# A change to a kernel

A Trainium2 kernel in raw Bass. Each change is traced through the code before it is run; then its result is given, and at the end why.

## The inputs

The reference program's inputs, by name, type and shape:

~~~text
x: float32 [8, 256, 512]
ctx_2048: float32 [8, 256, 512]
mask_BxS2_ff1: float32 [8, 256]
L0_xattn_Wq: float32 [512, 512]
L0_xattn_bq: float32 [512]
L0_xattn_Wk: float32 [512, 512]
L0_xattn_bk: float32 [512]
L0_xattn_Wv: float32 [512, 512]
L0_xattn_bv: float32 [512]
L0_xattn_Wqf: float32 [64, 32]
L0_xattn_Wkf: float32 [64, 32]
L0_xattn_Wo: float32 [512, 512]
L0_xattn_bo: float32 [512]
L0_ffn_w_gate: float32 [2048, 512]
L0_ffn_w_up: float32 [2048, 512]
L0_ffn_w_down: float32 [512, 2048]
L0_ffn_subln_weight: float32 [2048]
~~~

## The kernel

This version passes the check below. Parts that the changes do not touch are left out, as marked.

~~~python
from contextlib import ExitStack
from itertools import groupby
import numpy as np
import concourse.bass as bass
from concourse import mybir
from concourse.alu_op_type import AluOpType as ALU
ACT = mybir.ActivationFunctionType
F32 = mybir.dt.float32
F32R = mybir.dt.float32r
BF16 = mybir.dt.bfloat16
AX_X = mybir.AxisListType.X
P = 128
NB = 8
T = 256
H = 512
KC = H // P
NP = 8
FI = 2048
HF = FI // 2
VW = 66
VP = 68
NT = NB * T // P
WARM = 13
TERNARY_AFTER = ((2, "keys"), (3, "values"), (5, "kv"))
Y_ON_DVE = (0, 1, 2, 3, 4, 6, 8, 10, 11, 15, 16, 17, 18, 19, 21, 22, 23, 24, 26, 28, 30)
YK_ON_DVE = (1, 3, 4, 5, 6, 8, 10, 11, 12, 14, 15, 16, 17, 18, 19, 20, 22, 23, 25, 26, 28, 30)
YB_ON_ACT = (1, 3, 9, 13, 16, 17, 18, 19, 20, 21, 22, 25, 27, 28, 29)
HIGH_BANKS = (27, 29, 31)
HALVED = (14, 15)
FLOW = (
    "X0@6 V0.4 X1@7 V4.8 V8.12 L1 V12.18 W0.0@6 W0.1@7 Q0@0123 V18.24 A0@0123 K7 P6 F7 X2@5 S0@4 P7 X3@4 S1@5 W1.0@6 W1.1@7",
    "G0.0 Q1 U0.0 A1 G0.1 U0.1 G1.0 S2 U1.0 L2 X4 X5 G1.1 U1.1 W2.0 W2.1 S3 G2.0",
    "U2.0 Q2 G2.1 U2.1 L3 D0 A2 G3.0 U3.0 D1 X6 G3.1 U3.1 X7 S4 S5 W3.0 D2@3 W3.1",
    "G4.0 L4 U4.0 Q3 G4.1 U4.1 A3 G5.0 U5.0 X8 G5.1 D3 X9 S6 U5.1 S7 W4.1 D4@3 W4.0",
    "G6.0 Q4 U6.0 G6.1 A4 U6.1 D5 G7.0 U7.0 L5 X10 S8 X11 G7.1 U7.1 S9 W5.1 D6 L6",
    "W5.0 G8.0 Q5 U8.0 A5 G8.1 U8.1 D7 G9.0 X12 U9.0 G9.1 S10 X13 U9.1 S11 W6.0 D8@1 W6.1",
    "G10.0 Q6 L7 U10.0 A6 G10.1 U10.1 X14 X15 G11.0 S12 U11.0 W7.0 G11.1 S13 U11.1 W7.1",
    "G12.0 U12.0 Q7 D9@1 A7 G12.1 U12.1 D10 S14 S15 G13.0 U13.0 G13.1 U13.1 G14.0 U14.0 G14.1 U14.1 G15.0 U15.0 G15.1 U15.1 D11@3 D12 D13@0 D14@1 D15@45",
)
MAGIC = 12582912.0
COST = {
    "pe": {"kT#.#.#.#": 0.1135, "v#.#.#.#": 0.2285, "kf#.#.#.#": 0.027, "kv#.#.#.#": 0.06, "qT#.#.#.#": 0.117, "qf#.#.#.#": 0.0535,
           "pr#.#.#": 0.229, "at#.#.#.#.#": 0.055, "G#.#": 0.2157, "G#.#.#.#": 0.2157, "U#.#": 0.2157, "U#.#.#.#": 0.2157, "D#.#": 0.2157,
           "xT#.#": 0.109},
    "act": {
        "R#": 0.91, "RR#": 0.96, "Wk.hi#": 0.54, "Wo.hi#": 0.96, "Wq.hi#": 0.96, "Wv.hi#": 0.54, "ctx#.hi#": 0.95,
        "kT#.#.all": 0.36,  "kv#.#": 0.2, "oT#.#.hi": 0.49, "dy#.#": 0.49, "dr#.#": 0.49,
        "qT#.#.all": 0.36, "qf#.#.rows": 0.48, "w#.#.abs": 1.91, "w#.#.fma": 1.99, "xT#.hi": 0.48, "xq#.m": 0.71,
        "yk#": 1.15, "zz#": 1.05,
    },
    "dve": {
        "Wk.lo#": 0.61, "Wo.lo#": 1.16, "Wq.lo#": 1.14, "Wv.lo#": 0.67, "Y#": 1.13, "Z#": 1.14, "am#": 0.6, "ctx#.lo#": 1.13,
        "dt#.#": 0.62, "du#.#": 0.62, "kf#.#.rows": 0.65,
        "ln#.#.agg": 0.09, "ln#.#.bst": 0.6, "oT#.#.lo": 0.6, "on#.#": 0.6, "sx#": 0.12,
        "sy#": 0.08, "v#.#.rows": 0.61, "w#.#.min": 1.14, "w#.#.tern": 0.6, "w#.mean": 0.06, "w#.scale": 0.14, "w#.sum": 0.07, "x#.#": 0.6,
        "xT#.lo": 0.6, "xm#": 0.46, "xn#": 0.46, "xq#.b": 0.33, "y#": 0.66, "y#.#": 0.39, "yb#": 0.6, "yk#": 0.72, "ym#": 1.13,
        "zeros": 0.24,
    },
    "pool": {
        "CW": 0.25, "Y#": 2.33, "c#": 0.22, "cc#": 0.1, "cm#": 0.03, "crs#": 0.18, "kk#": 0.1, "kvh#": 1.5, "kvl#": 1.52,
        "ln#.#.rstd": 0.53, "ln#.#.var": 0.1, "mx#": 0.29, "ones": 0.09, "rs#": 0.47, "so#": 0.16, "ss#": 0.11, "sx#": 0.25, "sxi#": 0.2,
# ... lines 62 to 64 left out
LAND = {"xqT#": 2.5, "yqT#": 4.3, "yqT#.#": 3.2}
SLACK = 0.1
URGENT = {}
HOLDS = ("Y", "xbo")
HELD = ("kk", "xn", "xm", "yb", "yk")
def kind(name):
    return "".join("#" if d else "".join(g) for d, g in groupby(name, str.isdigit))
class Plan:
    def __init__(self):
        self.steps = []
        self.index = {}
    def add(self, lane, name, cost, waits, fn, dma=None):
        waits = [w for w in waits if w]
        assert name not in self.index, name
        self.index[name] = len(self.steps)
        self.steps.append((lane, name, cost, waits, fn, dma))
        return name
    def queues(self):
# ... lines 83 to 87 left out
        for i, (lane, _, _, waits, _, _) in enumerate(self.steps):
# ... lines 89 to 93 left out
        busy = [COST.get(s[0], {}).get(kind(s[1]), s[2]) for s in self.steps]
        late = [0.2 if s[0] == "pe" else 0.17 for s in self.steps]
        need = [1e9] * n
        t = 0.0
        for i in lanes["pe"]:
            need[i] = t
            t += busy[i]
        level = [i for i in range(n) if not missing[i]]
        before = list(missing)
# ... lines 103 to 114 left out
        free = {lane: 1.9 if lane == "act" else 0.0 for lane in lanes}
# ... lines 116 to 118 left out
        for _ in range(n):
# ... lines 120 to 142 left out
            if dma is None:
                free[lane] = t + busy[i]
                end = t + busy[i] + late[i]
                if lane == "pool" and name.startswith(HOLDS):
                    held = (t, t + busy[i])
            elif kind(name) in LAND:
                free[lane] = t + 0.47
                end = t + LAND[kind(name)]
            else:
                free[lane] = t + 0.47
                moved = max(moved, t + 1.0) + cost
                end = moved + 1.1
            for u in users[i]:
                missing[u] -= 1
                due[u] = max(due[u], end - (0.08 if self.steps[u][0] == lane != "pe" and dma is None else 0.0))
                if not missing[u] and self.steps[u][0] != "pe":
                    open_[self.steps[u][0]].append(u)
        return out
    def emit(self, nc, block, sems, dma_sems):
        order = self.queues()
        wanted = {w for s in self.steps for w in s[3]}
        at = {}
        for lane, q in order.items():
            count = 0
            for i in q:
                _, name, _, _, _, dma = self.steps[i]
                if dma is None:
                    if name in wanted:
                        count += 1
                        at[name] = (sems[lane], count)
        issued = {}
        for lane, q in order.items():
            for i in q:
                _, name, _, _, _, dma = self.steps[i]
                if dma is not None:
                    issued[dma] = issued.get(dma, 0) + 16
                    at[name] = (dma_sems[dma], issued[dma])
        def run(lane, eng):
            seen = {}
            for i in order.get(lane, []):
                _, name, _, waits, fn, dma = self.steps[i]
                need = {}
                for w in waits:
                    s, v = at[w]
                    if need.get(s, (0, None))[0] < v:
                        need[s] = (v, w)
                for s, (v, _) in need.items():
                    if seen.get(s, 0) < v:
                        eng.wait_ge(s, v)
                        seen[s] = v
                last = fn(eng)
                if dma is not None:
                    last.then_inc(dma_sems[dma], 16)
                elif name in at:
                    last.then_inc(sems[lane], 1)
        block.tensor(lambda e: run("pe", e))
        block.scalar(lambda e: run("act", e))
        block.vector(lambda e: run("dve", e))
        block.gpsimd(lambda e: run("pool", e))
        def sync(e):
            run("sp", e)
            e.wait_ge(dma_sems["out"], issued["out"])
        block.sync(sync)
def xattn_bitffn_kernel(nc, x_d, ctx_d, wk_d, wv_d, wq_d, wo_d, feat_d, small_d, bv_d, bo_d, g_d, wg_d, wu_d, wd_d, out_d):
    pl = Plan()
    add = pl.add
    dma_names = ["xqT0", "xqT1", "xqT2", "yqT0", "yqT1", "yqT2", "yqT3"] + [f"yqH{i}.{hh}" for i in HALVED for hh in range(2)]
    with ExitStack() as es:
        def sb(name, shape, dt):
            return es.enter_context(nc.sbuf_tensor(name, shape, dt))
        ps = es.enter_context(nc.psum_tensor("ps", [P, 8, 512], F32))
        small = sb("small", [P, 152], F32)
        eye, bq, bk, mask = small[:, 0:128], small[:, 128:132], small[:, 132:136], small[:, 136:152]
        kvc = sb("kvc", [P, NB, NP, 33], F32)
        cm = sb("cm", [P, 4], F32)
        wsum = sb("wsum", [P, 12], F32)
        wst = sb("wst", [P, 16], F32)
        st = sb("st", [P, 2, NT, 6], F32)
        mv = sb("mv", [P, 2, NT, 2], F32)
        lnv = sb("lnv", [P, 2, NT], F32)
        rstd = sb("rstd", [P, 2, NT], F32)
        tk = sb("tk", [P, 18, NT], F32)
        AM, SXI, SX, SX3, CC, C2, S0, S1, SS, VE, RS, CRS, M0, M1, MX, SYI, SO, KK = range(18)
        sy = sb("sy", [P, NT], F32)
        es.enter_context(nc.sbuf_tensor("pad352", [P, 88], F32, side="right"))
        fkr = es.enter_context(nc.sbuf_tensor("fkr", [P, 384], F32, side="right"))
        with ExitStack() as queries:
            wqh = queries.enter_context(nc.sbuf_tensor("wqh", [P, KC, H], F32R, side="right"))
            wql = queries.enter_context(nc.sbuf_tensor("wql", [P, KC, H], F32R, side="right"))
        yqTq = es.enter_context(nc.sbuf_tensor("yqTq", [P, 16, P], BF16, side="right"))
        es.enter_context(nc.sbuf_tensor("kept", [P, 3072], F32, side="right"))
        woh = sb("woh", [P, KC, H], F32R)
        wol = sb("wol", [P, KC, H], F32R)
        with ExitStack() as keys_place:
            kT = keys_place.enter_context(nc.sbuf_tensor("kT", [P, 1024], F32))
        qoh = sb("qoh", [P, 1024], F32R)
        qol = sb("qol", [P, 1024], F32R)
        tern = [sb(n, [P, 4 * FI], BF16) for n in ("tg", "tu", "td")]
        g_b = sb("g_b", [P, FI], F32)
        bo_b = sb("bo_b", [P, H], F32)
        xs = sb("xs", [P, NT, H], F32)
        xn = sb("xn", [P, 2, H], F32)
        top = es.enter_context(ExitStack())
        with ExitStack() as upper:
            kT_last = upper.enter_context(nc.sbuf_tensor("kT_last", [P, 1024], F32))
            qT = upper.enter_context(nc.sbuf_tensor("qT", [P, 1024], F32))
            upper.enter_context(nc.sbuf_tensor("low1", [P, 1024], F32))
            rows_of = upper.enter_context(nc.sbuf_tensor("rows_of", [P, 2, H], F32))
        aph = top.enter_context(nc.sbuf_tensor("aph", [P, 2048], F32R))
        apl = top.enter_context(nc.sbuf_tensor("apl", [P, 2048], F32R))
        with ExitStack() as early:
            def sbk(name, shape, dt):
                return early.enter_context(nc.sbuf_tensor(name, shape, dt))
# ... lines 256 to 262 left out
        def sbt(name, shape, dt):
            return top.enter_context(nc.sbuf_tensor(name, shape, dt))
        qf = sbt("qf", [P, 2048], F32)
        rb = sbt("rb", [P, HF], F32)
        zb = sbt("zb", [P, 3, HF], F32)
        xq32 = sbt("xq32", [P, H], F32)
        xqb = sbt("xqb", [P, H], BF16)
        xqT = sbt("xqT", [P, 3, KC, P], BF16)
        yqb = sbt("yqb", [P, FI], BF16)
        yqT2 = sbt("yqT", [P, 2, 16, P], BF16)
        top.close()
        yqTe = sb("yqTe", [P, 2, 16, P], BF16)
        rbe = sb("rbe", [P, HF], F32)
        zbe = sb("zbe", [P, HF], F32)
        LATE = NT - 3
        zuser = {}
        for u in range(2 * NT):
            zuser[u] = u % 3 if u < 2 * NT - 6 else {26: 2, 27: 3, 28: 0, 29: 1, 30: 2, 31: 3}[u]
        def zbuf(u):
            z = zuser[u]
            before = [w for w in range(u) if zuser[w] == z]
            return zbe[:, :] if z == 3 else zb[:, z, :], before[-1] if before else None
        def yqT(i):
            return yqTq[:, :, :] if i == NT - 1 else yqTe[:, i - LATE, :, :] if i in (LATE, LATE + 1) else yqT2[:, i % 2, :, :]
        def f32(ap):
            return ap.bitcast(F32)
        def dma(name, mb, waits, out, in_, sem):
            if sem not in dma_names:
                dma_names.append(sem)
            return add("sp", name, 2.9 * mb, waits, lambda e: e.dma_start(out, in_), sem)
        def mm(name, cost, waits, out, lhsT, rhs, start, stop):
            return add("pe", name, cost, waits, lambda e: e.matmul(out, lhsT, rhs, start=start, stop=stop))
        def act(name, cost, waits, out, in_, func, **kw):
            return add("act", name, cost, waits, lambda e: e.activation(out, in_, func, **kw))
        def tt(lane, name, cost, waits, out, a, b, op):
            return add(lane, name, cost, waits, lambda e: e.tensor_tensor(out, a, b, op))
        def ts(lane, name, cost, waits, out, a, s1, s2, op0, op1):
            return add(lane, name, cost, waits, lambda e: e.tensor_scalar(out, a, s1, s2, op0, op1))
        def stt(name, cost, waits, out, a, s, b, op0, op1):
            return add("dve", name, cost, waits, lambda e: e.scalar_tensor_tensor(out, a, s, b, op0, op1))
        def recip(name, cost, waits, out, a):
            return add("dve", name, cost, waits, lambda e: e.reciprocal(out, a))
        def products(tag, cost, waits, out, left, right, first=True, last=True):
            (lh, ll), (rh, rl) = left, right
            mm(tag + ".0", cost, waits, out, lh, rh, first, False)
            mm(tag + ".1", cost, [], out, lh, rl, False, False)
            return mm(tag + ".2", cost, [], out, ll, rh, False, last)
        add("pool", "cm0", 0.05, [], lambda e: e.memset(cm[:, 0:1], MAGIC))
        add("pool", "cm2", 0.05, [], lambda e: e.memset(cm[:, 2:3], -MAGIC))
        add("pool", "cm3", 0.05, [], lambda e: e.memset(cm[:, 3:4], 1e-8))
        add("pool", "cm1", 0.05, [], lambda e: e.memset(cm[:, 1:2], -0.5))
        act("table", 0.2, ["cm3"], wst[:, 13:14], cm[:, 3:4], ACT.Abs_reciprocal_sqrt)
        add("pool", "ones", 0.2, [], lambda e: e.memset(vt[:, :, :, :].rearrange("p a b (c d) -> p a b c d", c=2)[:, :, :, :, 32:34], 1.0))
        slot = [xs[:, 4 * s:4 * s + 4, :].rearrange("p a b -> p (a b)") for s in range(4)]
        slot_user = [[], [], [], []]
        def load_slot(name, s, src):
            return dma(name, 1.0, slot_user[s], slot[s], src, f"slot{s}")
        def split(tag, s, n, hi, lo, loads, war=()):
            w = FI // n
            slot_user[s] = []
            for h in range(n):
                c = slice(w * h, w * h + w)
                waits = [loads[h % len(loads)], *war]
                hh = act(f"{tag}.hi{h}", 0.06 + w * 8.7e-4, waits, hi[:, c], slot[s][:, c], ACT.Copy)
                slot_user[s].append(tt("dve", f"{tag}.lo{h}", 0.07 + w * 1.04e-3, [hh] + waits, lo[:, c], slot[s][:, c], f32(hi[:, c]), ALU.subtract))
            return slot_user[s]
        def flat(t):
            return t[:, :, :].rearrange("p a b -> p (a b)")
        bank_user = {b: [] for b in range(8)}
        listed = []
        open_banks = set()
        turn = [0]
        end1 = f"kv{NB - 1}.7.1.1"
        def ctx_load(b, n=1):
            w = KC * T // n
            for h in range(n):
                c = slice(w * h, w * h + w)
                dma(f"ctx{b}.in{h}", 0.5 / n, ctx_lo[b - 2] if b > 1 else [], craw[:, b % 2, c], ctx_d[b][:, c], f"ctx{b % 2}.{h}")
        def ctx_split(b, n=1):
            war = [f"v{b - 2}.1.3.2"] if b > 1 else []
            w = KC * T // n
            ctx_lo[b] = []
            for h in range(n):
                o = slice(w * h, w * h + w)
                c = slice(1024 * (b % 2) + w * h, 1024 * (b % 2) + w * h + w)
                act(f"ctx{b}.hi{h}", 0.06 + w * 8.7e-4, [f"ctx{b}.in{h}"] + war, aph[:, c], craw[:, b % 2, o], ACT.Copy)
                ctx_lo[b].append(tt("dve", f"ctx{b}.lo{h}", 0.07 + w * 1.04e-3, [f"ctx{b}.in{h}", f"ctx{b}.hi{h}"] + war, apl[:, c], craw[:, b % 2, o], f32(aph[:, c]), ALU.subtract))
        ctx_lo = {}
        cw = [slice(H * c, H * c + H) for c in range(KC)]
        def load_piece(c):
            dma(f"Wk.in{c}", 0.25, [], slot[0][:, cw[c]], wk_d[:, cw[c]], f"Wk{c}")
        def load_values(c):
            dma(f"Wv.in{c}", 0.25, [], slot[1][:, cw[c]], wv_d[:, cw[c]], f"Wv{c}")
        ctx_load(0, 4)
        for c in range(KC):
            load_piece(c)
        dma("small", 0.1, [], small[:, :], small_d, "small")
        dma("feat", 0.2, [], fkr[:, :], feat_d[:, 0:384], "feat")
        for c in range(KC):
# ... lines 362 to 368 left out
        Wq_lo = split("Wq", 2, 2, flat(wqh), flat(wql), ["Wq"])
        dma("g", 1.0, [], g_b[:, :], g_d, "g")
        raw_d = [wg_d, wu_d, wd_d]
        chunk_slot = [3, 0, 1, 2]
        def ternary_load(w):
            for c in range(4):
                s = chunk_slot[c]
                ld = load_slot(f"w{w}.{c}", s, raw_d[w][:, c * 2048:c * 2048 + 2048])
                act(f"w{w}.{c}.abs", 1.85, [ld], tern[w][:, c * 2048:c * 2048 + 2048], slot[s], ACT.Abs, accum_out=wsum[:, 4 * w + c:4 * w + c + 1])
        def ternary(w, b):
            q = 4 * w
            add("dve", f"w{w}.sum", 0.07, [f"w{w}.{c}.abs" for c in range(4)],
                lambda e: e.tensor_reduce(wst[:, q:q + 1], wsum[:, q:q + 4], AX_X, ALU.add))
            total = ps[:, b, 511:512]
            mm(f"w{w}.all", 0.25, [f"w{w}.sum", "ones"] + bank_user[b], total, wst[:, q:q + 1].broadcast_to((P, P)), vt[:, 0, 0, 32:33], True, True)
            bank_user[b] = [ts("dve", f"w{w}.mean", 0.1, [f"w{w}.all"], wst[:, q + 2:q + 3], total, 1.0 / (FI * H), 1e-5, ALU.mult, ALU.max)]
            recip(f"w{w}.scale", 0.07, [f"w{w}.mean"], wst[:, q + 3:q + 4], wst[:, q + 2:q + 3])
            for c in range(4):
# ... lines 387 to 392 left out
        def means(b, stage):
            if (b, stage) in TERNARY_AFTER:
                w = TERNARY_AFTER.index((b, stage))
                ternary(w, {"keys": 4, "kv": 2, "values": 6}[stage])
                if w < 2:
                    ternary_load(w + 1)
                else:
                    ts("pool", "CW", 0.3, ["w0.mean", "w1.mean"], CW, Mg, Mg, Mu, ALU.mult, ALU.mult)
                    load_slot("Wo", 3, wo_d)
                    for n in range(6):
                        dma(f"x{n}", 0.5, slot_user[n // 2], xs[:, 2 * n:2 * n + 2, :], x_d[n], f"x{n}")
                    ln1(0)
        Mg, Mu, Md = wst[:, 2:3], wst[:, 6:7], wst[:, 10:11]
        CW = wst[:, 12:13]
        def kT_of(b):
            return kT_last if b == NB - 1 else kT
        def qT_of(a):
            return qT if a else xn[:, :, :].rearrange("p t c -> p (t c)")
        def keys(b):
# ... lines 412 to 422 left out
            for oq, kc in order:
                waits = [ctx_lo[b][kc * len(ctx_lo[b]) // KC], Wk_lo[kc]]
                if kc == 0 and oq % 2 == 0:
                    waits += bank_user[banks[oq]]
                ws = slice(P * oq, P * oq + P)
                cs = slice(c0 + T * kc, c0 + T * kc + T)
# ... lines 429 to 432 left out
        def values(b, t):
# ... lines 434 to 436 left out
            for kc in range(KC):
                cs = slice(c0 + T * kc + P * t, c0 + T * kc + P * t + P)
                for z in range(3):
                    def call(kc=kc, cs=cs, z=z):
                        waits = [Wv_lo[kc]] + ctx_lo[b] + (bank_user[4 + t] if kc == z == 0 else [])
                        left, right = apl if z == 2 else aph, wol if z == 1 else woh
                        last = kc == KC - 1 and z == 2
                        (open_banks.remove if last else open_banks.add)(4 + t)
                        k = mm(f"v{b}.{t}.{kc}.{z}", 0.23, waits, out, left[:, cs], right[:, kc, :], kc == z == 0, last)
                        if last:
                            dst = vt[:, (2 * b + t) % 4, :, :].rearrange("p a (c d) -> p a c d", c=2)[:, :, :, 0:32]
                            src = out.rearrange("p (a c d) -> p a c d", a=NP, c=2)
                            bvv = bv_b[:, :].rearrange("p (a c d) -> p a c d", a=NP, c=2)
                            bank_user[4 + t] = [tt("dve", f"v{b}.{t}.rows", 0.62, [k, "bv", "ones"], dst, src, bvv, ALU.add)]
                    calls.append(call)
            return calls
        def features(b):
            for t in range(2):
                i = 2 * b + t
                for q in range(4):
                    for r in range(4):
                        for c in range(2):
                            waits = [f"kT{b}.{q}.all", "feat"] + (bank_user[r] if t == q == c == 0 else [])
                            o = T * q + P * t + 64 * c
                            left, right = kT_of(b)[32 * r:32 * r + 32, o:o + 64], fkr[32 * r:32 * r + 32, 64 * r:64 * r + 64]
                            out = ps[64 * c:64 * c + 64, r, 256 * t + 64 * q:256 * t + 64 * q + 64]
                            add("pe", f"kf{i}.{q}.{r}.{c}", 0.015, waits, lambda e, out=out, left=left, right=right, at=(32 * r, 64 * c): e.matmul(out, left, right, start=True, stop=True, tile_position=at))
            for r in range(4):
                dst = kp[:, :, 256 * r:256 * r + 256]
# ... lines 466 to 468 left out
                bank_user[r] = [stt(f"kf{b}.{r}.rows", 0.65, ready, dst, src, 0.0, on, ALU.max, ALU.mult)]
        def head(pr, hd):
            return 8 * (pr // 4) + 4 * hd + pr % 4
        def kv(b):
            calls = []
            base = 6 if b == NB - 1 else 0
            for half in range(2):
                for pr in range(4 * half, 4 * half + 4):
                    for t in range(2):
                        for c in range(2):
                            def call(half=half, pr=pr, t=t, c=c):
                                i = 2 * b + t
                                waits = [f"kf{b}.{r}.rows" for r in range(4)] + [f"v{b}.{t}.rows"] + (bank_user[base + half] if pr % 4 == t == c == 0 else [])
                                h = head(pr, c)
                                o = 256 * (h % 4) + 64 * (h // 4)
                                out = ps[64 * c:64 * c + 64, base + half, 33 * (pr % 4):33 * (pr % 4) + 33]
                                left, right = kp[:, t, o:o + 64], vt[:, i % 4, h // 2, 34 * (h % 2):34 * (h % 2) + 33]
                                k = add("pe", f"kv{b}.{pr}.{t}.{c}", 0.06, waits, lambda e: e.matmul(out, left, right, start=t == 0, stop=t == 1, tile_position=(0, 64 * c)))
                                if pr % 4 == 3 and t == 1 and c == 1:
                                    src = ps[:, base + half, 0:132].rearrange("p (c d) -> p c d", c=4)
                                    bank_user[base + half] = [act(f"kv{b}.{half}", 0.3, [f"kv{b}.{pr}.1.{z}" for z in range(2)], kvc[:, b, 4 * half:4 * half + 4, :], src, ACT.Copy)]
                            calls.append(call)
            return calls
        def bank():
            if listed:
                b = listed.pop(0)
            else:
                b = 4 + turn[0] % 4
                turn[0] += 1
            assert b not in open_banks
            return b
        def ln_stats(w, i, ready):
            add("dve", f"ln{w}.{i}.bst", 0.61, ready, lambda e: e.bn_stats(st[:, w, i, :], xs[:, i, :]))
            add("dve", f"ln{w}.{i}.agg", 0.08, [f"ln{w}.{i}.bst"], lambda e: e.bn_aggr(mv[:, w, i, :], st[:, w, i, :]))
            ts("pool", f"ln{w}.{i}.var", 0.25, [f"ln{w}.{i}.agg"], lnv[:, w, i:i + 1], mv[:, w, i, 1:2], 1.0, 1e-5, ALU.mult, ALU.add)
            return tt("pool", f"ln{w}.{i}.rstd", 0.47, [f"ln{w}.{i}.var", "cm1"], rstd[:, w, i:i + 1], lnv[:, w, i:i + 1], cm[:, 1:2], ALU.pow)
        def ln1(a):
            for t in range(2):
                i = 2 * a + t
                r = ln_stats(0, i, [f"x{a}"])
                war = [f"xT{i - 2}.3"] + ([f"oT0.{t}.hi", f"oT0.{t}.lo"] if a == 1 else []) if a else [f"warm{WARM - 1}"]
                ts("dve", f"xn{i}", 0.34, [r, f"ln0.{i}.agg"] + war, xn[:, t, :], xs[:, i, :], mv[:, 0, i, 0:1], rstd[:, 0, i:i + 1], ALU.subtract, ALU.mult)
        def transposes(tag, rows, waits):
            b = bank()
            for kc in range(KC):
                out, src = ps[:, b, P * kc:P * kc + P], rows[:, P * kc:P * kc + P]
                add("pe", f"{tag}.{kc}", 0.11, (waits + bank_user[b] + ["small"]) if kc == 0 else [], lambda e, out=out, src=src: e.transpose(out, src, eye))
            return b, f"{tag}.3"
        def s1(a, t):
            i = 2 * a + t
            b, k = transposes(f"xT{i}", xn[:, t, :], [f"xn{i}"])
            src = ps[:, b, :].rearrange("p (a c) -> p a c", a=KC)
            def cols(z):
                return z[:, 0:1024].rearrange("p (a c) -> p a c", a=KC)[:, :, P * t:P * t + P]
            act(f"xT{i}.hi", 0.5, [k], cols(aph), src, ACT.Copy)
            bank_user[b] = [tt("dve", f"xT{i}.lo", 0.62, [k, f"xT{i}.hi"], cols(apl), src, f32(cols(aph)), ALU.subtract)]
        def s2(a, halves=range(2)):
            for o2 in halves:
                b = bank()
                for oq in (2 * o2, 2 * o2 + 1):
                    out = ps[:, b, 256 * (oq % 2):256 * (oq % 2) + 256]
                    ws = slice(P * oq, P * oq + P)
                    for kc in range(KC):
                        waits = []
                        if kc == 0:
                            waits = Wq_lo + [f"xT{2 * a}.lo", f"xT{2 * a + 1}.lo"] + (bank_user[b] if oq % 2 == 0 else [])
                        cs = slice(T * kc, T * kc + T)
                        k = products(f"qT{a}.{oq}.{kc}", 0.1077, waits, out, (wqh[:, kc, ws], wql[:, kc, ws]), (aph[:, cs], apl[:, cs]), kc == 0, kc == KC - 1)
                bank_user[b] = [act(f"qT{a}.{oq}.all", 0.4, [k, "small"], qT_of(a)[:, T * oq:T * oq + T], ps[:, b, 256 * (oq % 2):256 * (oq % 2) + 256], ACT.Identity, bias=bq[:, oq:oq + 1]) for oq in (2 * o2, 2 * o2 + 1)]
        def s3(a):
            banks = [bank() for r in range(4)]
            for q2 in range(2):
                for r in range(4):
                    for c in range(2):
# ... lines 543 to 545 left out
                        left, right = fkr[rows, weights:weights + 64], qT_of(a)[rows, T * q:T * q + T]
                        waits = [f"qT{a}.{q}.all", "feat"] + (bank_user[banks[r]] if q2 == c == 0 else [])
                        add("pe", f"qf{a}.{q2}.{r}.{c}", 0.0535, waits, lambda e, out=out, left=left, right=right, at=(32 * r, 64 * c): e.matmul(out, left, right, start=True, stop=True, tile_position=at))
            war = [f"at{a - 1}.1.1.{r}.{hd}" for r in range(4) for hd in range(2)] if a else ctx_lo[NB - 1]
            for r in range(4):
# ... lines 551 to 553 left out
        def s4(a):
            banks = [[bank() for hd in range(2)] for n in range(2)]
            for n in range(2):
                for q2 in range(2):
                    for r in range(4):
                        for hd in range(2):
                            pr, rows = 4 * q2 + r, slice(64 * hd, 64 * hd + 64)
                            waits = [f"qf{a}.{r}.rows"] if n == q2 == hd == 0 else []
                            if q2 == r == 0:
                                waits = waits + bank_user[banks[n][hd]] + [f"kv{a}.0", f"kv{a}.1"]
                            out = ps[32 * r:32 * r + 32, banks[n][hd], 256 * q2:256 * q2 + 256]
                            left = kvc[rows, a, pr, 0:32] if n else kvc[rows, a, pr, 32:33].broadcast_to((64, 32))
                            right = qf[rows, T * pr:T * pr + T]
                            add("pe", f"at{a}.{n}.{q2}.{r}.{hd}", 0.055, waits, lambda e, out=out, left=left, right=right, at=(64 * hd, 32 * r): e.matmul(out, left, right, start=True, stop=True, tile_position=at))
            for hd in range(2):
                den, num = ps[:, banks[0][hd], :], ps[:, banks[1][hd], :]
                dens, nums = [[f"at{a}.{n}.1.{r}.{hd}" for r in range(4)] for n in range(2)]
                inv = kT[:, 512 * hd:512 * hd + 512]
                part = (rows_of if a else xn)[:, hd, :]
                hi, lo = [z[:, 512 * hd:512 * hd + 512] for z in (qoh, qol)]
                act(f"dy{a}.{hd}", 0.5, dens + ["cm3"], inv, den, ACT.Abs_reciprocal_sqrt, bias=cm[:, 3:4])
                act(f"dr{a}.{hd}", 0.5, [f"dy{a}.{hd}"], inv, inv, ACT.Square)
                bank_user[banks[0][hd]] = [stt(f"dt{a}.{hd}", 0.62, dens + [f"dr{a}.{hd}"], part, den, 1e-8, inv, ALU.add, ALU.mult)]
                stt(f"du{a}.{hd}", 0.62, [f"dt{a}.{hd}"], part, part, 2.0, inv, ALU.subtract, ALU.mult)
                bank_user[banks[1][hd]] = [tt("dve", f"on{a}.{hd}", 0.62, nums + [f"du{a}.{hd}"], part, num, part, ALU.mult)]
                act(f"oT{a}.{hd}.hi", 0.5, [f"on{a}.{hd}", f"du{a}.{hd}"], hi, part, ACT.Copy, scale=-1.0)
                stt(f"oT{a}.{hd}.lo", 0.62, [f"oT{a}.{hd}.hi", f"on{a}.{hd}"], lo, part, -1.0, f32(hi), ALU.mult, ALU.subtract)
            for i in (2 * a, 2 * a + 1):
                tt("pool", f"xbo{i}", 1.23, [f"xn{i}", "bo"], xs[:, i, :], xs[:, i, :], bo_b[:, :], ALU.add)
        def col(k, i):
            return tk[:, k, i:i + 1]
        def s6(a, t):
            i = 2 * a + t
            b = bank()
            for kc in (0, 2, 1, 3):
                hd = kc % 2
                o = 512 * hd + T * (kc // 2) + P * t
                cs = slice(o, o + P)
                waits = ([f"oT{a}.{hd}.lo"] if kc < 2 else []) + (Wo_lo + bank_user[b] if kc == 0 else [])
                k = products(f"pr{i}.{kc}", 0.2138, waits, ps[:, b, :], (qoh[:, cs], qol[:, cs]), (woh[:, kc, :], wol[:, kc, :]), kc == 0, kc == KC - 1)
            bank_user[b] = [tt("dve", f"x1.{i}", 0.62, [k, f"xbo{i}"], xs[:, i, :], ps[:, b, :], xs[:, i, :], ALU.add)]
            r = ln_stats(1, i, [f"x1.{i}"])
            war = [f"xq{i - 1}.b"] if i else [end1]
            ts("dve", f"xm{i}", 0.34, [r, f"ln1.{i}.agg"] + war, xq32[:, :], xs[:, i, :], mv[:, 1, i, 0:1], rstd[:, 1, i:i + 1], ALU.subtract, ALU.mult)
            add("dve", f"am{i}", 0.61, [f"xm{i}"], lambda e: e.tensor_reduce(col(AM, i), xq32[:, :], AX_X, ALU.max, apply_absolute_value=True))
            ts("pool", f"sxi{i}", 0.3, [f"am{i}"], col(SXI, i), col(AM, i), 1e-5, 1.0 / 127.0, ALU.max, ALU.mult)
            recip(f"sx{i}", 0.07, [f"sxi{i}"], col(SX, i), col(SXI, i))
            act(f"xq{i}.m", 0.7, [f"sx{i}", f"am{i}", f"xm{i}", "cm0"], xq32[:, :], xq32[:, :], ACT.Identity, scale=col(SX, i), bias=cm[:, 0:1])
            war = [f"xqT{i - 1}"] if i else [end1]
            add("dve", f"xq{i}.b", 0.34, [f"xq{i}.m"] + war, lambda e: e.tensor_scalar(xqb[:, :], xq32[:, :], MAGIC, None, ALU.subtract))
            war = [f"U{i - 3}.1"] if i > 2 else [end1]
            add("sp", f"xqT{i}", 0.4, [f"xq{i}.b"] + war, lambda e: e.dma_start_transpose(xqT[:, i % 3, :, :], xqb[:, :]), f"xqT{i % 3}")
            ts("pool", f"sx3{i}", 0.35, [f"sxi{i}"], col(SX3, i), col(SXI, i), col(SXI, i), col(SXI, i), ALU.mult, ALU.mult)
            tt("pool", f"cc{i}", 0.15, [f"sx3{i}", "CW"], col(CC, i), col(SX3, i), CW, ALU.mult)
            ts("pool", f"c2{i}", 0.25, [f"cc{i}"], col(C2, i), col(CC, i), col(CC, i), 1.0 / FI, ALU.mult, ALU.mult)
        def gate_up(i, h):
            calls = []
            base = 4 if 2 * i + h in HIGH_BANKS else 0
            for w, nm, b0 in ((0, "G", base), (1, "U", base + 2)):
                for kc in range(KC):
                    for n in range(2):
                        def call(w=w, nm=nm, b0=b0, kc=kc, n=n):
                            waits = []
                            if kc == 0 and n == 0:
                                waits = bank_user[b0] + bank_user[b0 + 1] + [f"xqT{i}"] + [f"w{w}.{c}.tern" for c in range(4)]
                            o = FI * kc + HF * h + 512 * n
                            last = kc == KC - 1 and n == 1
                            name = f"{nm}{i}.{h}" if last else f"{nm}{i}.{h}.{kc}.{n}"
                            mm(name, 0.2138, waits, ps[:, b0 + n, :], xqT[:, i % 3, kc, :], tern[w][:, o:o + 512], kc == 0, kc == KC - 1)
                            if last:
                                gate_rows() if nm == "G" else up_rows()
                        calls.append(call)
            u = 2 * i + h
            zs, z_before = zbuf(u)
            two = u >= 2 * NT - 6
            r_ = rbe if two and u % 2 else rb
            r_war = f"qT{NB - 1}.3.3.2" if u == 2 * NT - 5 else f"zz{u - (2 if u > 2 * NT - 6 else 1)}" if u else end1
            def gate_rows():
                g = ps[:, base:base + 2, :].rearrange("p a b -> p (a b)")
                act(f"R{u}", 0.95, [f"G{i}.{h}", r_war], r_[:, :], g, ACT.Relu)
                bank_user[base] = bank_user[base + 1] = [f"R{u}"]
                act(f"RR{u}", 0.97, [f"R{u}"], r_[:, :], r_[:, :], ACT.Square)
            def up_rows():
                war = [f"yb{z_before}"] if z_before is not None else [end1] + [f"oT{NB - 1}.{hd}.{z}" for hd in range(2) for z in ("hi", "lo")] if u == 27 else [end1]
                bank_user[base + 2] = bank_user[base + 3] = [tt("dve", f"Z{u}", 1.15, [f"U{i}.{h}", f"RR{u}"] + war, zs, ps[:, base + 2:base + 4, :].rearrange("p a b -> p (a b)"), r_[:, :], ALU.mult)]
                quick = u in Y_ON_DVE
                act(f"zz{u}", 1.07, [f"Z{u}"], r_[:, :], zs, ACT.Square, accum_out=col(S0 + h, i))
                tt("dve" if quick else "pool", f"Y{u}", 1.15 if quick else 2.3, [f"Z{u}", f"zz{u}", "g"], zs, zs, g_b[:, HF * h:HF * h + HF], ALU.mult)
                add("dve", f"ym{u}", 1.15, [f"Y{u}"], lambda e: e.tensor_reduce(col(M0 + h, i), zs, AX_X, ALU.max, apply_absolute_value=True))
                if h:
                    quantize()
            def quantize():
                tt("pool", f"ss{i}", 0.15, [f"zz{u - 1}", f"zz{u}"], col(SS, i), col(S0, i), col(S1, i), ALU.add)
                ts("pool", f"ve{i}", 0.25, [f"ss{i}", f"c2{i}"], col(VE, i), col(SS, i), col(C2, i), 1e-6, ALU.mult, ALU.add)
                tt("pool", f"rs{i}", 0.47, [f"ve{i}", "cm1"], col(RS, i), col(VE, i), cm[:, 1:2], ALU.pow)
                tt("pool", f"crs{i}", 0.15, [f"rs{i}", f"cc{i}"], col(CRS, i), col(RS, i), col(CC, i), ALU.mult)
                ts("pool", f"mx{i}", 0.35, [f"ym{u - 1}", f"ym{u}", f"crs{i}"], col(MX, i), col(M0, i), col(M1, i), col(CRS, i), ALU.max, ALU.mult)
                ts("pool", f"syi{i}", 0.3, [f"mx{i}"], col(SYI, i), col(MX, i), 1e-5, 1.0 / 127.0, ALU.max, ALU.mult)
                recip(f"sy{i}", 0.07, [f"syi{i}"], sy[:, i:i + 1], col(SYI, i))
                tt("dve" if i >= NT - 3 else "pool", f"kk{i}", 0.1, [f"sy{i}", f"crs{i}"], col(KK, i), sy[:, i:i + 1], col(CRS, i), ALU.mult)
                tt("pool", f"so{i}", 0.15, [f"syi{i}", "w2.mean"], col(SO, i), col(SYI, i), Md, ALU.mult)
                for hh in range(2):
                    v = 2 * i + hh
                    z = zbuf(v)[0]
                    ready = [f"kk{i}", f"ym{v}", f"Y{v}", "cm0"]
                    if v in YK_ON_DVE:
                        ts("dve", f"yk{v}", 0.72, ready, z, z, col(KK, i), cm[:, 0:1], ALU.mult, ALU.add)
                    else:
                        act(f"yk{v}", 1.13, ready, z, z, ACT.Identity, scale=col(KK, i), bias=cm[:, 0:1])
                    war = [f"yqT{i - 1}.{hh}" if i - 1 in HALVED else f"yqT{i - 1}"] if i else [end1]
                    dst = yqb[:, HF * hh:HF * hh + HF]
                    if v in YB_ON_ACT:
                        act(f"yb{v}", 1.0, [f"yk{v}", "cm2"] + war, dst, z, ACT.Identity, bias=cm[:, 2:3])
                    else:
                        add("dve", f"yb{v}", 0.6, [f"yk{v}"] + war, lambda e, dst=dst, z=z: e.tensor_scalar(dst, z, MAGIC, None, ALU.subtract))
                war = [f"qT{NB - 1}.3.3.2"] if i == NT - 1 else [f"qT{NB - 1}.3.3.2" if i == LATE else f"qf{NB - 1}.1.3.1"] if i in (LATE, LATE + 1) else [f"D{i - 2}.15"] if i > 1 else [end1]
                if i in HALVED:
                    for hh in range(2):
                        add("sp", f"yqT{i}.{hh}", 0.9, [f"yb{2 * i + hh}"] + war,
                            lambda e, hh=hh: e.dma_start_transpose(yqT(i)[:, 8 * hh:8 * hh + 8, :], yqb[:, HF * hh:HF * hh + HF]), f"yqH{i}.{hh}")
                else:
                    add("sp", f"yqT{i}", 1.8, [f"yb{2 * i}", f"yb{2 * i + 1}"] + war, lambda e: e.dma_start_transpose(yqT(i), yqb[:, :]), f"yqT{i % 4}")
            return calls
        def down(i):
            calls = []
            cell = {}
            n = 2 if i == NT - 1 else 1
            w = H // n
            for j, c in [(j, c) for js in (range(0, 8), range(8, 16)) for c in range(n) for j in js]:
                def call(j=j, c=c):
                    waits = []
                    if j == 0:
                        cell[c] = bank()
                        open_banks.add(cell[c])
                        waits = [f"yqT{i}.0" if i in HALVED else f"yqT{i}"] + [f"w2.{z}.tern" for z in range(4)] + bank_user[cell[c]]
                    if j == 8 and i in HALVED:
                        waits = [f"yqT{i}.1"]
                    b = cell[c]
                    k = mm(f"D{i}.{j}" if c == n - 1 else f"D{i}.{j}.{c}", 0.2138 / n, waits, ps[:, b, 0:w], yqT(i)[:, j, :], tern[2][:, 512 * j + w * c:512 * j + w * c + w], j == 0, j == 15)
                    if j == 15:
                        open_banks.remove(b)
                        cs = slice(w * c, w * c + w)
                        tag = f"{i}" if n == 1 else f"{i}.{c}"
                        bank_user[b] = [stt(f"y{tag}", 0.7 / n, [k, f"so{i}", f"ln1.{i}.bst", f"xm{i}"], xs[:, i, cs], ps[:, b, 0:w], col(SO, i), xs[:, i, cs], ALU.mult, ALU.add)]
                        dma(f"out{tag}", 0.25 / n, [f"y{tag}"], out_d[i // 2, :, i % 2, cs], xs[:, i, cs], "out")
                calls.append(call)
            return calls
        def run_all(calls):
            for call in calls:
                call()
        zeros = xn[:, 0, 0:320].bitcast(BF16)
        add("dve", "zeros", 0.3, [], lambda e: e.memset(xn[:, 0, 0:320], 0.0))
        for n in range(WARM):
            mm(f"warm{n}", 0.427, ["zeros"], ps[:, 7, :], zeros[:, 0:128], zeros[:, 128:640], True, True)
        ternary_load(0)
        last = NB - 1
        for b in range(last):
            keys(b)
            means(b, "keys")
            if b >= 1:
                ctx_load(b + 1)
            else:
                ctx_split(1)
            run_all(values(b, 0))
            if b:
                run_all(kv(b - 1))
            means(b, "kv")
# ... lines 721 to 728 left out
        for word in " ".join(FLOW).split():
            word, _, banks = word.partition("@")
            listed += [int(z) for z in banks]
            c, (n, _, m) = word[0], word[1:].partition(".")
            n = int(n)
            if c == "V":
                run_all(last_values[n:int(m)])
                if int(m) == len(last_values):
                    dma("bo", 0.25, [f"v{last}.0.rows", f"v{last}.1.rows"], bo_b[:, :], bo_d, "bo")
                    Wo_lo += split("Wo", 3, 2, flat(woh), flat(wol), ["Wo"], [f"v{last}.1.3.2"])
                    for b in range(6, NB):
                        dma(f"x{b}", 0.5, slot_user[b // 2], xs[:, 2 * b:2 * b + 2, :], x_d[b], f"x{b}")
            elif c == "K":
# ... lines 742 to 766 left out
        sems = {lane: es.enter_context(nc.semaphore(f"s_{lane}")) for lane in ("pe", "act", "dve", "pool", "sp")}
        dma_sems = {n: es.enter_context(nc.semaphore(f"q_{n}")) for n in dma_names}
        with nc.Block() as block:
            pl.emit(nc, block, sems, dma_sems)
_INS = ["x", "ctx", "wk", "wv", "wq", "wo", "feat", "small", "bv", "bo", "g", "wg", "wu", "wd"]
def kernel(**inputs):
# ... lines 773 to 777 left out
    def rows(w, k):
        return w.T.reshape(k, P, -1).transpose(1, 0, 2).reshape(P, -1)
    def wide(v):
        return _np.broadcast_to(v, (P, v.size))
    def cols(v):
        return v.reshape(-1, P).T
# ... lines 784 to 788 left out
    small = _np.concatenate([_np.eye(P, dtype=_np.float32), cols(a["L0_xattn_bq"]), cols(a["L0_xattn_bk"]), cols(a["mask_BxS2_ff1"].reshape(-1))], 1)
# ... lines 790 to 800 left out
    for name in _INS:
        v = _np.ascontiguousarray(laid[name])
        arrays[f"in_{name}_dram"] = v
        args.append(nc.dram_tensor(f"in_{name}_dram", v.shape, _mybir.dt.from_np(v.dtype), kind="ExternalInput").ap())
    args.append(nc.dram_tensor("out_0_dram", (NB, P, 2, H), _mybir.dt.float32, kind="ExternalOutput").ap())
# ... lines 806 to 809 left out
~~~

## The check

Each version is built for the chip and then run in the instruction-level simulator with its race detector on. The run must end, and the outputs must be finite and agree with the reference within bounds. A version can fail by a data race, a semaphore race, a deadlock, NaN or inf, wrong values, a read of memory that it has not written, or a refusal by the build. The simulator fills memory that was never written with NaN and refuses most reads of bytes that still belong to an earlier tile. The race detector takes semaphore waits and drains, with what follows from them, as order. Queue order serves between TensorE's matmuls and transposes, except in the row-tile case below; on another engine it does not order a compute instruction's write after an earlier compute instruction's read, whatever the distance. It also counts as data races, when nothing orders them, two engines on one PSUM bank and 32-partition quadrant, reads included; two matmuls from different row tiles of one tiling mode into one bank and quadrant; and two Pool instructions in which different Q7 cores both read or both write the same 16 partitions, the cores being counted from each operand's start partition. A wait on an engine's compute instruction covers its earlier compute instructions. Most reads of SBUF or PSUM bytes last written under another tensor's name are refused, padding included.

## Change 1, to the kernel above

~~~diff
--- before.py
+++ after.py
@@ -26,7 +26,7 @@
 YK_ON_DVE = (1, 3, 4, 5, 6, 8, 10, 11, 12, 14, 15, 16, 17, 18, 19, 20, 22, 23, 25, 26, 28, 30)
 YB_ON_ACT = (1, 3, 9, 13, 16, 17, 18, 19, 20, 21, 22, 25, 27, 28, 29)
 HIGH_BANKS = (27, 29, 31)
-HALVED = (14, 15)
+HALVED = (14,)
 FLOW = (
     "X0@6 V0.4 X1@7 V4.8 V8.12 L1 V12.18 W0.0@6 W0.1@7 Q0@0123 V18.24 A0@0123 K7 P6 F7 X2@5 S0@4 P7 X3@4 S1@5 W1.0@6 W1.1@7",
     "G0.0 Q1 U0.0 A1 G0.1 U0.1 G1.0 S2 U1.0 L2 X4 X5 G1.1 U1.1 W2.0 W2.1 S3 G2.0",
@@ -214,6 +214,7 @@
         small = sb("small", [P, 152], F32)
         eye, bq, bk, mask = small[:, 0:128], small[:, 128:132], small[:, 132:136], small[:, 136:152]
         kvc = sb("kvc", [P, NB, NP, 33], F32)
+        eyeb = sb("eyeb", [P, P], BF16)
         cm = sb("cm", [P, 4], F32)
         wsum = sb("wsum", [P, 12], F32)
         wst = sb("wst", [P, 16], F32)
@@ -312,6 +313,7 @@
         add("pool", "cm3", 0.05, [], lambda e: e.memset(cm[:, 3:4], 1e-8))
         add("pool", "cm1", 0.05, [], lambda e: e.memset(cm[:, 1:2], -0.5))
         act("table", 0.2, ["cm3"], wst[:, 13:14], cm[:, 3:4], ACT.Abs_reciprocal_sqrt)
+        add("dve", "eyeb", 0.2, ["small"], lambda e: e.tensor_copy(eyeb[:, :], eye))
         add("pool", "ones", 0.2, [], lambda e: e.memset(vt[:, :, :, :].rearrange("p a b (c d) -> p a b c d", c=2)[:, :, :, :, 32:34], 1.0))
         slot = [xs[:, 4 * s:4 * s + 4, :].rearrange("p a b -> p (a b)") for s in range(4)]
         slot_user = [[], [], [], []]
@@ -637,9 +639,10 @@
                 war = [f"yb{z_before}"] if z_before is not None else [end1] + [f"oT{NB - 1}.{hd}.{z}" for hd in range(2) for z in ("hi", "lo")] if u == 27 else [end1]
                 bank_user[base + 2] = bank_user[base + 3] = [tt("dve", f"Z{u}", 1.15, [f"U{i}.{h}", f"RR{u}"] + war, zs, ps[:, base + 2:base + 4, :].rearrange("p a b -> p (a b)"), r_[:, :], ALU.mult)]
                 quick = u in Y_ON_DVE
-                act(f"zz{u}", 1.07, [f"Z{u}"], r_[:, :], zs, ACT.Square, accum_out=col(S0 + h, i))
-                tt("dve" if quick else "pool", f"Y{u}", 1.15 if quick else 2.3, [f"Z{u}", f"zz{u}", "g"], zs, zs, g_b[:, HF * h:HF * h + HF], ALU.mult)
-                add("dve", f"ym{u}", 1.15, [f"Y{u}"], lambda e: e.tensor_reduce(col(M0 + h, i), zs, AX_X, ALU.max, apply_absolute_value=True))
+                y, junk, free = (r_[:, :], qf[:, HF * h:HF * h + HF], [f"at{NB - 1}.1.1.{r}.{hd}" for r in range(4) for hd in range(2)]) if i == NT - 1 else (zs, r_[:, :], [f"zz{u}"])
+                act(f"zz{u}", 1.07, [f"Z{u}"] + (free if i == NT - 1 else []), junk, zs, ACT.Square, accum_out=col(S0 + h, i))
+                tt("dve" if quick else "pool", f"Y{u}", 1.15 if quick else 2.3, [f"Z{u}", "g"] + (free if i < NT - 1 else []), y, zs, g_b[:, HF * h:HF * h + HF], ALU.mult)
+                add("dve", f"ym{u}", 1.15, [f"Y{u}"], lambda e: e.tensor_reduce(col(M0 + h, i), y, AX_X, ALU.max, apply_absolute_value=True))
                 if h:
                     quantize()
             def quantize():
@@ -654,7 +657,7 @@
                 tt("pool", f"so{i}", 0.15, [f"syi{i}", "w2.mean"], col(SO, i), col(SYI, i), Md, ALU.mult)
                 for hh in range(2):
                     v = 2 * i + hh
-                    z = zbuf(v)[0]
+                    z = (rbe if hh else rb)[:, :] if i == NT - 1 else zbuf(v)[0]
                     ready = [f"kk{i}", f"ym{v}", f"Y{v}", "cm0"]
                     if v in YK_ON_DVE:
                         ts("dve", f"yk{v}", 0.72, ready, z, z, col(KK, i), cm[:, 0:1], ALU.mult, ALU.add)
@@ -667,6 +670,8 @@
                     else:
                         add("dve", f"yb{v}", 0.6, [f"yk{v}"] + war, lambda e, dst=dst, z=z: e.tensor_scalar(dst, z, MAGIC, None, ALU.subtract))
                 war = [f"qT{NB - 1}.3.3.2"] if i == NT - 1 else [f"qT{NB - 1}.3.3.2" if i == LATE else f"qf{NB - 1}.1.3.1"] if i in (LATE, LATE + 1) else [f"D{i - 2}.15"] if i > 1 else [end1]
+                if i == NT - 1:
+                    return
                 if i in HALVED:
                     for hh in range(2):
                         add("sp", f"yqT{i}.{hh}", 0.9, [f"yb{2 * i + hh}"] + war,
@@ -674,6 +679,16 @@
                 else:
                     add("sp", f"yqT{i}", 1.8, [f"yb{2 * i}", f"yb{2 * i + 1}"] + war, lambda e: e.dma_start_transpose(yqT(i), yqb[:, :]), f"yqT{i % 4}")
             return calls
+        def last_transposes(hh):
+            i, b = NT - 1, 6 + hh
+            out = ps[:, b, :].bitcast(BF16)
+            for j in range(8):
+                o = HF * hh + P * j
+                waits = [f"yb{2 * i + hh}", "eyeb"] + bank_user[b] if j == 0 else []
+                add("pe", f"yT{hh}.{j}", 0.065, waits, lambda e, o=o, j=j: e.transpose(out[:, P * j:P * j + P], yqb[:, o:o + P], eyeb[:, :]))
+            src = out.rearrange("p (a c) -> p a c", a=8)
+            act(f"yqT{i}.{hh}.0", 0.5, [f"yT{hh}.7"], yqT(i)[:, 8 * hh:8 * hh + 4, :], src[:, 0:4, :], ACT.Copy)
+            add("dve", f"yqT{i}.{hh}.1", 0.5, [f"yT{hh}.7"], lambda e: e.tensor_copy(yqT(i)[:, 8 * hh + 4:8 * hh + 8, :], src[:, 4:8, :]))
         def down(i):
             calls = []
             cell = {}
@@ -682,12 +697,14 @@
             for j, c in [(j, c) for js in (range(0, 8), range(8, 16)) for c in range(n) for j in js]:
                 def call(j=j, c=c):
                     waits = []
+                    if i == NT - 1 and c == 0 and j % 8 == 0:
+                        last_transposes(j // 8)
                     if j == 0:
                         cell[c] = bank()
                         open_banks.add(cell[c])
-                        waits = [f"yqT{i}.0" if i in HALVED else f"yqT{i}"] + [f"w2.{z}.tern" for z in range(4)] + bank_user[cell[c]]
-                    if j == 8 and i in HALVED:
-                        waits = [f"yqT{i}.1"]
+                        waits = ([f"yqT{i}.0.{z}" for z in range(2)] if i == NT - 1 else [f"yqT{i}.0" if i in HALVED else f"yqT{i}"]) + [f"w2.{z}.tern" for z in range(4)] + bank_user[cell[c]]
+                    if j == 8:
+                        waits = [f"yqT{i}.1"] if i in HALVED else [f"yqT{i}.1.{z}" for z in range(2)] if i == NT - 1 else []
                     b = cell[c]
                     k = mm(f"D{i}.{j}" if c == n - 1 else f"D{i}.{j}.{c}", 0.2138 / n, waits, ps[:, b, 0:w], yqT(i)[:, j, :], tern[2][:, 512 * j + w * c:512 * j + w * c + w], j == 0, j == 15)
                     if j == 15:
~~~

### Trace

1. The diff, in order.
- `HALVED = (14,)`: semaphores `yqH15.*` are no longer created.
- `eyeb`: a new [128,128] bf16 tensor, 256 bytes per partition, on the left side.
- DVE instruction `eyeb` copies `eye` into it.
- `up_rows`, tile 15 only: `zz30/31` write junk into `qf`, and `Y30/31` write `rb`/`rbe` instead of `zs`.
- `quantize`, tile 15: `z` becomes `rb`/`rbe`, and the function returns before the transposing DMA.
- `last_transposes(hh)`: 8 PE transposes from `yqb` into bank 6+hh, then an ACT copy and a DVE copy into `yqTq`.
- `down(15)`: calls it at j=0 and j=8 and waits on the new names.

2. Space. The late layout can be added up.
- Left small tensors: 608 + 8448 + 16 + 48 + 64 + 768 + 256 + 128 + 128 + 1152 + 64 = 11680.
- Right: 352 + 1536 + 4096 + 12288 = 18272. `wqh` and `wql` are 16384, the same span as `yqTq` plus `kept`.
- `woh`/`wol` 16384, `qoh`/`qol` 8192, `tern` 49152, `g_b` 8192, `bo_b` 2048, `xs` 32768, `xn` 4096: 120832.
- `aph`/`apl` 16384.
- `qf` 8192, `rb` 4096, `zb` 12288, `xq32` 2048, `xqb` 1024, `xqT` 3072, `yqb` 4096, `yqT` 8192: 43008.

The total is 210176, and 210432 with `eyeb`. About 208 KiB usable is about 212,800, so about 2,400 bytes remain. The `early` layout is partly left out and its total cannot be formed.

3. Is `eyeb` written before its first read? Its instruction waits on the DMA `small`, which fills `eye`. `yT0.0` waits on `"eyeb"`. Every value in the identity is exact in bf16. This closes.

4. Tile 15's elementwise chain, u=30 (h=0, `rb`) and u=31 (h=1, `rbe`). `R31` waits on `zz29`, the last writer of `rbe`, and `R30` waits on `zz28` for `rb`. `Z31` reads `r_`, and `Y31`, now writing `r_`, waits on `Z31`. `zz31` only reads `zs`, which `Y31` no longer writes, so dropping `zz31` from `Y31`'s waits leaves no hazard. `ym31` reads `y` after `Y31`. `yk31` rewrites `rbe` with waits on `ym31` and `Y31`; `yb31` waits on `yk31`. The closure variable `y` is local to each `up_rows` call, so the lambda keeps the right operand.

5. Is `qf` free as junk? Its last readers are the `at7.*` matmuls. `zz30` and `zz31` wait on `at7.1.1.r.hd` for all eight (r, hd), the last matmuls of group n=1, which are later on PE than the n=0 ones. `rbe`, `zbe` and `yqTe` take the place of `aph`/`apl`: 8192 + 4096 + 4096 = 16384, which ends where `qf` begins. No overlap.

6. Names and semaphores. `yb30/31` use `war = yqT14.{hh}`, and 14 is still in `HALVED`, so those names exist. The removed DMA `yqT15.*` had carried `qT7.3.3.2` as its guard on the old `wqh` bytes. The new copies wait on `yT{hh}.7`. PE matmuls start and complete in program order, and a PE wait covers earlier PE instructions, so the `qT7` reads are covered. `yqT15.0.0` and `yqT15.0.1` do not collide with any other name.

7. Operands of the transposes. The output is `ps[:, b, :].bitcast(BF16)`, 1024 bf16 elements, one 2 KiB bank. The Trainium skill, PSUM page, says transposes write the input dtype, and that 2-byte elements go out in pairs as whole words. Each run is 128 elements starting at 256·j bytes: even and aligned, so all land correctly. The first transpose clears only bits of its bank, and nothing accumulates there. Reads of bf16 from PSUM by ACT and DVE are allowed.

8. Are banks 6 and 7 free? `G15.1` is u=31, in `HIGH_BANKS`, so U31 fills banks 6 and 7, and `Z31` is their user. `yT0.0` adds `bank_user[6]`, and `yT1.0` adds `bank_user[7]`. `D15@45` uses banks 4 and 5. `D12` takes an unlisted bank from 4 to 7, but its `y12` is then the entry in `bank_user`. No PE write meets an unfinished reader.

9. What happens on bank 6 after `yT0.7`? Two instructions read it:
- `act("yqT15.0.0", 0.5, ["yT0.7"], ..., src[:, 0:4, :], ACT.Copy)`
- `add("dve", "yqT15.0.1", 0.5, ["yT0.7"], ... src[:, 4:8, :])`

ACT reads bytes 0 to 1023 of bank 6 and DVE reads bytes 1024 to 2047, both on all 128 partitions and so in all four quadrants. Is there an order? Each waits only on `yT0.7`. Neither names the other, and `emit` issues waits only from the list.

Could a later ACT or DVE wait imply it? An unrelated step queued before either one cannot depend on the other copy, since only `D15.*` uses these names. The two can start together, about 0.2 µs after `yT0.7`.

10. Do disjoint columns excuse it? No. The Trainium skill, PSUM page, says ScalarE and VectorE reads of one bank and quadrant at once raise the collision even at disjoint columns. The check counts two engines on one bank and quadrant, reads included. Elsewhere the printed code serialises: `xT{i}.lo` waits on `xT{i}.hi`, and `dt` waits on `dr`, which follows `dy`. Here that link is absent. The same pair repeats at hh=1 on bank 7: `yqT15.1.0` and `yqT15.1.1` both wait on `yT1.7` alone.

11. The remaining places. `D15.0` waits on both hh=0 copies, and the first c=0 matmul at j=8 waits on both hh=1 copies. The c=1 groups come later on PE, with the j=8 wait repeated. Their SBUF writes are disjoint: chunks 8hh to 8hh+3 and 8hh+4 to 8hh+7. `yT1.*` is queued after `D15.7` for both c, and depends on `yb31`, which needs nothing from D15. No cycle is seen; the body of `queues` is partly left out.

12. Weighing. Space, operands, write order and values close. The one fault is the unordered ACT and DVE read of banks 6 and 7, which no queue order removes. The forecast is a data race of the PSUM bank kind, reported first at `yqT15.0.0` against `yqT15.0.1`.

Verdict before the run: it fails with a data race (chance of passing: 4 in 100).

### Result

The version failed with a data race.

~~~text
PsumBankConflict: PSUM bank conflict (core 0): Activation READ(ps) and the earlier DVE READ(ps) both use PSUM bank 6, partitions 0-31, and nothing orders them: the earlier instruction is DVE instruction #505 and engine Activation is only synchronized with DVE instructions through #501.
Prior Instruction I-5340 : DVE TensorCopy wait:S[s_pe]>=454 out=[dt.bfloat16@yqTq_set+512:[[2048, 128], [1, 512]]] in=[dt.bfloat16@ps_set+6656:[[8192, 128], [1, 512]]]  update:S[s_dve]++1
Current Instruction I-4225 : ACT Activation wait:S[s_pe]>=454 out=[dt.bfloat16@yqTq_set:[[2048, 128], [1, 512]]] in=[dt.bfloat16@ps_set+6144:[[8192, 128], [1, 512]], 0, 1, 0] func=ActivationFunctionType.Copy  update:S[s_act]++1
~~~

## Trying a fix

Steps 9 and 10 found it: DVE #505, reading `ps` from 6656, is `yqT15.0.1`; the Activation from 6144 is `yqT15.0.0`. Both wait only for `s_pe` 454, while Activation knows DVE through #501. One added wait in `last_transposes` orders both `hh` pairs.

~~~diff
--- before.py
+++ after.py
@@ -689,5 +689,5 @@
             src = out.rearrange("p (a c) -> p a c", a=8)
             act(f"yqT{i}.{hh}.0", 0.5, [f"yT{hh}.7"], yqT(i)[:, 8 * hh:8 * hh + 4, :], src[:, 0:4, :], ACT.Copy)
-            add("dve", f"yqT{i}.{hh}.1", 0.5, [f"yT{hh}.7"], lambda e: e.tensor_copy(yqT(i)[:, 8 * hh + 4:8 * hh + 8, :], src[:, 4:8, :]))
+            add("dve", f"yqT{i}.{hh}.1", 0.5, [f"yT{hh}.7", f"yqT{i}.{hh}.0"], lambda e: e.tensor_copy(yqT(i)[:, 8 * hh + 4:8 * hh + 8, :], src[:, 4:8, :]))
         def down(i):
             calls = []
~~~

The DVE copy now starts only after the ACT copy of the same bank has completed, for bank 6 and for bank 7. The ACT copy is added first and depends on no DVE copy of its own half, so the edge closes no cycle. No bytes, banks or DMA counts change. The remaining risk is a second fault hidden by the first, in the `qf` junk writes or in left-out lines; the printed waits cover those places. Chance of passing: 92 in 100.

The patched version passed the check.

The run confirms that the added wait closes the conflict and that no other fault shows behind it; the patched version was not run on a chip. It cures the fault: the DVE copy starts only after the ACT copy of its bank. It gives up the overlap of the two copies in each half, and keeps the rest of the change. The bank 7 pair was mended by the same line; that pair was not tested alone. The section on the fix says that the printed waits cover the places of remaining risk; that is false for the left-out lines, for which only the run speaks.

## Why change 1 failed

The rule stands in the check: two engines on one PSUM bank and quadrant need an order, reads included. Before the change, tile 15 went from `yqb` to `yqTq` by two transposing DMAs, one for each half, so neither engine read PSUM on that path.

The Trainium skill's PSUM page measured ScalarE reads against VectorE reads, disjoint columns included: when the streams overlap, `PSUM_COLLISION` is raised and the readers mostly get wrong data. A chip would likely be harmed, as both copies are released by the same count (not run).

The trace in hindsight. Steps 9 and 10 decided it: one shared wait, one bank, all four quadrants.

Step 9 is false in "cannot depend on the other copy", and step 12 in "which no queue order removes". `emit` waits on counts, so a wait on a later instruction covers earlier ones. `yk31` runs on ACT, and `yb31` on DVE waits for it. With `yqT15.0.0` queued before `yk31`, and `yb31` before `yqT15.0.1`, the bank 6 pair would be ordered. The order comes from `queues`, partly left out; the message settles that no such order arose.

Bank 7's pair in step 10 is likely a race too (not run). Step 11's absence of a cycle rested partly on `queues`; the patched version ran to its end with the same waits and one more. Step 12 lets space close although step 2 could not total the `early` layout; that rested on left-out lines, and the build settled it.

To carry over. When two engines access PSUM, check that the accesses lie in different banks or different quadrants, or that waits order one after the other, directly or through other instructions; disjoint columns of one bank are not enough, even for reads.
